# A change to a kernel

A Trainium2 kernel in raw Bass. Each change is traced through the code before it is run; then its result is given, and at the end why.

## The inputs

From the reference program:

~~~python
kernel_name = 'mk_conv_seq_d2_conv_nhwc256_r4_d8293d'
~~~

The reference program's inputs, by name, type and shape:

~~~text
x: float32 [16, 28, 28, 64]
L0_conv_ln1_g0: float32 [64]
L0_conv_ln1_b0: float32 [64]
L0_conv_qkv_w0: float32 [64, 192]
L0_conv_qkv_b0: float32 [192]
L0_conv_bias_tab0: float32 [169, 8]
L0_conv_proj_w0: float32 [64, 64]
L0_conv_proj_b0: float32 [64]
L0_conv_ln2_g0: float32 [64]
L0_conv_ln2_b0: float32 [64]
L0_conv_fc1_w0: float32 [64, 256]
L0_conv_fc1_b0: float32 [256]
L0_conv_fc2_w0: float32 [256, 64]
L0_conv_fc2_b0: float32 [64]
L0_conv_ln1_g1: float32 [64]
L0_conv_ln1_b1: float32 [64]
L0_conv_qkv_w1: float32 [64, 192]
L0_conv_qkv_b1: float32 [192]
L0_conv_bias_tab1: float32 [169, 8]
L0_conv_proj_w1: float32 [64, 64]
L0_conv_proj_b1: float32 [64]
L0_conv_ln2_g1: float32 [64]
L0_conv_ln2_b1: float32 [64]
L0_conv_fc1_w1: float32 [64, 256]
L0_conv_fc1_b1: float32 [256]
L0_conv_fc2_w1: float32 [256, 64]
L0_conv_fc2_b1: float32 [64]
L1_conv_gamma: float32 [1, 1, 1, 64]
L1_conv_beta: float32 [1, 1, 1, 64]
~~~

## The kernel

This version passes the check below. Parts that the changes do not touch are left out, as marked.

~~~python
import concourse.bass as bass
from concourse import mybir
from contextlib import ExitStack
F32 = mybir.dt.float32
F32R = mybir.dt.float32r
I32 = mybir.dt.int32
ACT = mybir.ActivationFunctionType
ALU = mybir.AluOpType
AX = mybir.AxisListType
IMAGES, SIDE, CH, HEADS, WS, SHIFT = 16, 28, 64, 8, 7, 3
HD = CH // HEADS
NTOK = WS * WS
WROW = SIDE // WS
PAIRS = IMAGES // 2
HALVES = 2 * PAIRS
WIN = 2 * WROW
TOK = WIN * NTOK
IMG_TOK = SIDE * SIDE
KROWS = 64 + NTOK
NROWS = 2 * NTOK
TILE = 4 * SIDE
TILES = IMG_TOK // TILE
PAIR_COLS = TILES * 128
LN_EPS = 1.001e-05
WH_EPS = 1e-05
WH_ITER = 5
GROUP = 16
THIRD = 3.0 / 8.0
MAGIC = float(0x5F3759DF)
NLINK = 8
TILES4 = 4
GWIN = WIN // 2
BANK = GWIN * 2 * NTOK
VECTORS = ['ln1_g', 'ln1_b', 'ln2_g', 'ln2_b', 'qkv_b', 'proj_b', 'fc2_b', 'fc1_b']
CON_AT, CON_COLS = {}, 0
# ... lines 36 to 40 left out
NRAW = 12 * CH
NVEC = 13
WGROUPS = ((0, 4), (4, 3))
XGROUPS = ((0, 1), (1, 4), (4, PAIRS))
def build(nc, x, par, gamma, beta, con, out):
    ctx = ExitStack()
    with ctx:
        def sb(name, shape, dt=F32):
            return ctx.enter_context(nc.sbuf_tensor(name, shape, dt))
        def sem(name):
            return ctx.enter_context(nc.semaphore(name))
        XW = [sb("XW0", [128, HALVES * TOK]), sb("XW1", [128, HALVES * TOK])]
# ... lines 53 to 56 left out
        XR = XW[0]
        conb = sb("conb", [128, CON_COLS])
        def con_view(name, rows=128):
            lo, n = CON_AT[name]
            return conb[0:rows, lo:lo + n]
# ... lines 62 to 83 left out
        G1, B1, G2, B2, QB, KB, VB, PB, F2B, FB = 0, 1, 2, 3, 4, 5, 6, 7, 8, 9
        vecb = sb("vecb", [128, 2, NVEC])
        P = []
# ... lines 87 to 103 left out
        kexp = sb("kexp", [128, 4, TOK])
        qexp = [sb(f"qexp{i}", [128, 4, TOK]) for i in range(2)]
        qsb = sb("qsb", [128, TOK])
        ksb = [sb(f"ksb{i}", [128, TOK]) for i in range(2)]
        vbd = [sb(f"vbd{i}", [KROWS, WIN * HEADS, 32]) for i in range(2)]
        nmax = sb("nmax", [KROWS, WIN, HEADS])
        nmaxw = sb("nmaxw", [KROWS, WIN, 2, HEADS], F32R)
# ... lines 111 to 114 left out
        dens = [nc.dram_tensor(f"dens{i}", (64, NTOK), F32, kind="Internal").ap() for i in range(2)]
# ... lines 116 to 138 left out
        psum = ctx.enter_context(nc.psum_tensor("psum", [128, 8, 512], F32))
        PS = [psum[:, i] for i in range(8)]
        SC = psum[:, 0:TILES4]
        bO, bA, bB, bX = PS[4], PS[5], PS[6], PS[7]
# ... lines 143 to 153 left out
        z_done, mz_done = sem("z_done"), sem("mz_done")
        w_link = sem("w_link")
        xc_ready, sq_done, var_ready, var_used, ln_link = (
            sem("xc_ready"), sem("sq_done"), sem("var_ready"), sem("var_used"), sem("ln_link"))
        xh_done, xl_done = sem("xh_done"), sem("xl_done")
        q_ready, k_ready, v_ready, s_ready, mxt_ready, st_ready, av_ready, proj_ready = (
            sem("q_ready"), sem("k_ready"), sem("v_ready"), sem("s_ready"), sem("mxt_ready"), sem("st_ready"),
            sem("av_ready"), sem("proj_ready"))
        q_done, k_done, v_done, exp_done, osb_done = (
            sem("q_done"), sem("k_done"), sem("v_done"), sem("exp_done"), sem("osb_done"))
        kexp_in, qexp_in = sem("kexp_in"), [sem(f"qexp_in{i}") for i in range(2)]
        max_done, nmaxw_done, rx_done, rec_done, res_done = (
            sem("max_done"), sem("nmaxw_done"), sem("rx_done"), sem("rec_done"), sem("res_done"))
# ... lines 167 to 173 left out
        relay_done = sem("relay_done")
        tt_ready, tt_done, cov_ready = sem("tt_ready"), sem("tt_done"), sem("cov_ready")
        w_pe, w_dve, w_pool = sem("w_pe"), sem("w_dve"), sem("w_pool")
        o_ready, o_done, s_out = sem("o_ready"), sem("o_done"), sem("s_out")
        def bias_of(p, table, blk, odd, grp, h4):
            t = p[table]
            rows = slice(0, KROWS)
            if table == "bn":
                rows, h4 = slice(64 * (h4 % 2), 64 * (h4 % 2) + NTOK), h4 // 2
            if blk:
                return t[rows, 1 if odd and grp else 0, h4, :, :]
            return t[rows, 0, h4, :, :].to_broadcast([rows.stop - rows.start, GWIN, 2 * NTOK])
        def xcols(blk, g):
            return XW[blk][:, bass.ds(g * TOK, TOK)]
        AHEAD = 3
        NSPLIT = HALVES - AHEAD
        NPREP = 6
        NCON, NPAR = 2, 3
        WSTEP = {n: i + 1 for i, n in enumerate(
# ... lines 193 to 195 left out
        PSTEP = {n: i + 1 for i, n in enumerate(
# ... lines 197 to 200 left out
        def _(sp):
            lo, n = CON_AT["ident"]
            sp.dma_start(conb[:, lo:lo + n], con["all"][:, lo:lo + n]).then_inc(s_ident, 16)
            for i, (b0, b1) in enumerate(XGROUPS):
                for b in range(b0, b1):
# ... lines 206 to 214 left out
            def spread_k(g1):
                sp.wait_ge(k_done, g1 + 1)
                if g1:
                    sp.wait_ge(s_ready, 2 * g1)
                for j in range(4):
                    sp.dma_start(kexp[j::4, j], ksb[g1 % 2][j::4, :]).then_inc(kexp_in, 16)
            def spread_q(g1):
                sp.wait_ge(q_done, g1 + 1)
                if g1 > 1:
                    sp.wait_ge(st_ready, 2 * (g1 - 1))
                for j in range(4):
                    sp.dma_start(qexp[g1 % 2][j::4, j], qsb[j::4, :]).then_inc(qexp_in[g1 % 2], 16)
            def gather(g, part):
                sp.wait_ge(osb_done, 2 * g + part + 1)
                if g:
                    sp.wait_ge(rec_done, 2 * g + part - 1)
                sp.dma_start(dpk[part][:, :], osb[part][HD::16, :].rearrange("q (j n) -> q j n", n=NTOK))\
                    .then_inc(den_in[part], 16)
            def to_rows(g, part):
                sp.wait_ge(rec_done, 2 * g + part + 1)
                if g:
                    sp.wait_ge(rec_in[part], 16 * g)
                sp.dma_start(dens[part], rpk[part][:, :]).then_inc(dens_in[part], 16)
            def from_rows(g, part):
                sp.wait_ge(dens_in[part], 16 * (g + 1))
                if g:
                    sp.wait_ge(att_done, 2 * g - 1 + part)
                sp.dma_start(rec[part][:, :], bass.AP(dens[part].tensor, 0, [[8 * NTOK, 8], [0, 16], [1, 8 * NTOK]]))\
                    .then_inc(rec_in[part], 16)
            sp.wait_ge(s_zero_x, 3)
            for blk in range(2):
                base = HALVES * blk
                for g1 in range(base, base + 2):
                    spread_k(g1)
                    spread_q(g1)
                for G in range(base, base + HALVES):
                    if G > base:
                        to_rows(G - 1, 0)
                        gather(G - 1, 1)
                        from_rows(G - 1, 0)
                        to_rows(G - 1, 1)
                        from_rows(G - 1, 1)
                    gather(G, 0)
                    if G + 2 < base + HALVES:
                        spread_k(G + 2)
                        spread_q(G + 2)
                G = base + HALVES - 1
                to_rows(G, 0)
                gather(G, 1)
                from_rows(G, 0)
                to_rows(G, 1)
                from_rows(G, 1)
            for b in range(PAIRS):
                sp.wait_ge(o_done, 2 * (b + 1))
                for w in range(2):
                    dst = out[b + PAIRS * w].rearrange("r q c -> (r q c)").rearrange("(p k) -> p k", p=TILE)
                    sp.dma_start(dst, pair_tok[b].rearrange("p (w k) -> p w k", w=2)[:, w, :]).then_inc(s_out, 16)
            sp.wait_ge(s_out, 16 * 2 * PAIRS)
        def pool_relay(pool, blk, b):
            src = XW[blk][:, bass.ds(b * 2 * TOK, 2 * TOK)].rearrange("p (i j r c) -> p i j r c", i=WROW, j=WROW, r=WS)
            if blk == 0:
# ... lines 276 to 306 left out
        def _(pool):
# ... lines 308 to 318 left out
            nc.gpsimd.memset(epsc[:, :], LN_EPS).then_inc(s_zero, 1)
            nc.gpsimd.memset(kexp[:, :, :], 0.0).then_inc(s_zero_x, 1)
            for i in range(2):
                nc.gpsimd.memset(qexp[i][:, :, :], 0.0).then_inc(s_zero_x, 1)
            pool.wait_ge(s_zero, 2)
            pool.wait_ge(s_zero_x, 3)
            for i in range(2):
                for w in range(2):
                    last = nc.gpsimd.memset(vbd[i][64 * w:64 * w + NTOK, :, 16 * w + HD:16 * w + HD + 1], 1.0)
            last.then_inc(s_zero, 1)
            def x_low(blk, g):
                pool.wait_ge(xh_done, NSPLIT * blk + g + 1)
                pool.wait_ge(xc_ready, HALVES * blk + g + AHEAD)
                nc.gpsimd.tensor_tensor(xl[:, :], xcols(blk, g + AHEAD), xh[:, :].bitcast(F32), ALU.subtract)\
                    .then_inc(xl_done, 1)
            def attn(g, part):
                pool.wait_ge(rec_in[part], 16 * (g + 1))
                pool.wait_ge(proj_ready, g)
                nc.gpsimd.tensor_tensor(
                    att[:, 4 * part:4 * part + 4, :], osb[part][:, :].rearrange("p (a n) -> p a n", a=4),
                    rec[part][:, :].rearrange("p (a n) -> p a n", a=4), ALU.mult).then_inc(att_done, 1)
            def step(base, g, first, split):
                if split:
                    x_low(base // HALVES, g)
                if not first:
                    attn(base + g - 1, 0)
                    attn(base + g - 1, 1)
            pool.wait_ge(s_con, 16 * NCON)
            for blk in range(2):
                base = HALVES * blk
                step(base, 0, True, True)
                step(base, 1, False, True)
                for it in range(1, PAIRS - 2):
                    for u in range(2):
                        step(base, it * 2 + u, False, True)
                for g in range(HALVES - 4, HALVES):
                    step(base, g, False, g + AHEAD < HALVES)
                attn(base + HALVES - 1, 0)
                attn(base + HALVES - 1, 1)
                if blk:
                    pool.wait_ge(w_dve, WSTEP["shift"])
                for it in range(0, PAIRS):
                    if blk == 0:
                        pool.wait_ge(mres_done, (it + 1) * 2)
                    pool_relay(pool, blk, it)
            pool.wait_ge(w_dve, WSTEP["trace"])
            nc.gpsimd.tensor_tensor(wcol[:, RSQ:RSQ + 1], wcol[:, TRACE:TRACE + 1], wcol[:, EXPO:EXPO + 1], ALU.pow)\
                .then_inc(w_pool, 1)
        @block.scalar
        def _(act):
# ... lines 369 to 371 left out
            act.dma_start(conb[:, mid:CON_COLS], con["all"][:, mid:CON_COLS]).then_inc(s_con, 16)
            act.dma_start(vecb[:, :, :].rearrange("p k v -> p (k v)"), par["vec"]).then_inc(s_par, 16)
            for k in range(2):
                act.dma_start(wraw[k], par["w"][k]).then_inc(s_par, 16)
# ... lines 376 to 379 left out
            def window_order(i):
                for b in range(*XGROUPS[i]):
                    dst = XW[0][:, b * IMG_TOK:(b + 1) * IMG_TOK]\
                        .rearrange("p (i j r c) -> p i r j c", i=WROW, j=WROW, r=WS)
                    for part, (t0, tn) in enumerate(WGROUPS):
                        n = 2 * b + part
                        act.wait_ge(s_tp, n + 1)
                        for t in range(tn):
                            src = PS[1 + n % 4][:, TILE * t:TILE * (t + 1)].rearrange("p (i r j) -> p i r j", i=WROW, r=WS)
                            last = nc.scalar.activation(dst[:, :, :, :, t0 + t], src, ACT.Copy)
                        last.then_inc(s_tpcp, 1)
            def square(g):
                act.wait_ge(xc_ready, g + 1)
                act.wait_ge(var_ready, g)
                nc.scalar.activation(sq[:, :], bX[:, 0:TOK], ACT.Square).then_inc(sq_done, 1)
            def variance(g, buf, first=False):
                act.wait_ge(var_ready, g + 1)
                if not first:
                    act.wait_ge(z_done, g - 1)
                nc.scalar.activation(lv[buf][:, :], bB[:, 0:TOK], ACT.Identity, bias=epsc[:, 0:1]).then_inc(var_used, 1)
            def x_high(blk, g):
                act.wait_ge(xc_ready, HALVES * blk + g + AHEAD)
                act.wait_ge(xl_done, NSPLIT * blk + g)
                nc.scalar.activation(xh[:, :], xcols(blk, g + AHEAD), ACT.Copy).then_inc(xh_done, 1)
            def evac_k(p, g1, buf, early=False):
                act.wait_ge(k_ready, g1 + 1)
                if not early:
                    act.wait_ge(st_ready, 2 * (g1 - 1))
                nc.scalar.activation(ksb[buf][:, :], bA[:, 0:TOK], ACT.Identity, bias=p["vec"][:, KB:KB + 1])\
                    .then_inc(k_done, 1)
            def evac_q(p, g1, buf, spread=None):
                act.wait_ge(q_ready, g1 + 1)
                act.wait_ge(s_ready, 2 * g1)
                if spread is not None:
                    act.wait_ge(qexp_in[1 - buf], 64 * spread)
                nc.scalar.activation(qsb[:, :], bB[:, 0:TOK], ACT.Identity, bias=p["vec"][:, QB:QB + 1])\
                    .then_inc(q_done, 1)
            def evac_v(g1, buf, prologue=False):
                act.wait_ge(v_ready, g1 + 1)
                if not prologue:
                    act.wait_ge(av_ready, 2 * (g1 - 1))
                for w in range(2):
                    nc.scalar.activation(vbd[buf][64 * w:64 * w + NTOK, :, 16 * w:16 * w + HD],
                                         bA[64 * w:64 * w + NTOK, :].rearrange("p (a d) -> p a d", d=HD),
                                         ACT.Copy).then_inc(v_done, 1)
            def expo(g, grp, first=False):
                act.wait_ge(st_ready, 2 * g + grp + 1)
                if not first:
                    act.wait_ge(av_ready, 2 * (g - 1) + grp + 1)
                for b in (0, 2):
                    nc.scalar.activation(pt[grp][:, b:b + 2, :], SC[0:KROWS, b:b + 2, 0:BANK], ACT.Exp)\
                        .then_inc(exp_done, 1)
            def o_copy(g, part, first=False):
                act.wait_ge(av_ready, 2 * g + part + 1)
                if not first:
                    act.wait_ge(att_done, 2 * (g - 1) + part + 1)
                nc.scalar.activation(osb[part][:, :], bO[:, 0:4 * NROWS], ACT.Copy).then_inc(osb_done, 1)
            def step(p, base, g, u, first, ahead, tail=None, pair=0):
                G = base + g
                f = first and base == 0
                expo(G, 0, f)
                if ahead > 1:
                    variance(G + 2, u)
                if not first:
                    o_copy(G - 1, 1, base == 0 and g == 1)
                if tail:
                    tail[0]()
                if ahead > 2:
                    x_high(base // HALVES, g)
                if ahead > 0:
                    evac_v(G + 1, 1 - u, f)
                expo(G, 1, f)
                if tail:
                    tail[1]()
                o_copy(G, 0, f)
                if ahead > 1:
                    evac_k(p, G + 2, u)
                    evac_q(p, G + 2, u, base // 2 + pair + 1)
                if ahead > 2:
                    square(G + 3)
            def start(p, base):
                evac_k(p, base, 0, True)
                evac_q(p, base, 0, base // 2 if base else None)
                evac_v(base, 0, True)
                if base:
                    square(base + 1)
                    act.wait_ge(mz_done, base)
                    variance(base + 1, 1)
                evac_k(p, base + 1, 1, True)
                evac_q(p, base + 1, 1, base // 2 + 1)
                square(base + 2)
            window_order(0)
# ... lines 472 to 477 left out
            window_order(2)
            act.wait_ge(s_tpcp, 2 * PAIRS)
            act.wait_ge(s_prep, NPREP)
            start(P[0], 0)
            for blk in range(2):
                base = HALVES * blk
                p = P[blk]
                if blk:
                    act.wait_ge(relay_done, 2)
                step(p, base, 0, 0, True, 3)
                if blk:
                    act.wait_ge(relay_done, PAIRS)
                step(p, base, 1, 1, False, 3)
                for it in range(1, PAIRS - 2):
                    for u in range(2):
                        step(p, base, it * 2 + u, u, False, 3, pair=it)
                def mstats(g, buf, first=False):
                    def msquare():
                        act.wait_ge(mxc, g + 1)
                        if not (blk == 0 and first and buf == 0):
                            act.wait_ge(mvar, g)
                        nc.scalar.activation(sq[:, :], mX[buf][:, 0:TOK], ACT.Square).then_inc(msq, 1)
                    def mvariance():
                        act.wait_ge(mvar, g + 1)
                        if first:
                            act.wait_ge(z_done, base + HALVES)
                        else:
                            act.wait_ge(mz_done, g - 1)
                        nc.scalar.activation(lv[buf][:, :], mV[:, 0:TOK], ACT.Identity, bias=epsc[:, 0:1])\
                            .then_inc(mvar_used, 1)
                    return msquare, mvariance
                def gelus(g, m, first=False):
                    for c in (2 * m, 2 * m + 1):
                        act.wait_ge(fc1_ready, 4 * g + c + 1)
                        if not first:
                            act.wait_ge(fc2_ready, g)
                        nc.scalar.activation(hid[c], mF1[c % 2][:, 0:TOK], ACT.Gelu,
                                             bias=p["vec"][:, FB + c:FB + c + 1]).then_inc(gelu_done, 1)
                def mstep(g, u, stats=None, first=False):
                    gelus(g, 0, first)
                    if stats:
                        stats[0]()
                    gelus(g, 1, first)
                    if stats:
                        stats[1]()
                def first_stats(u):
                    msquare, mvariance = mstats(base + u, u, True)
                    msquare()
                    mvariance()
# ... lines 527 to 538 left out
                    def next_variance():
                        act.wait_ge(mz_done, nxt - 1)
                        variance(nxt, 0, True)
# ... lines 542 to 558 left out
        def _(dve):
# ... lines 560 to 567 left out
            def chain(semaphore):
                count = [0]
                def link(ins):
                    count[0] += 1
                    ins.then_inc(semaphore, 1)
                    dve.wait_ge(semaphore, count[0])
                return link
            plink = chain(s_prep)
            def widen(k):
                for w in range(2):
                    r = slice(CH * w, CH * w + CH)
                    for lo, name in ((0, "wq"), (CH, "wk")):
                        last = nc.vector.tensor_copy(
                            P[k][name][r, :].rearrange("p (a w g) -> p a w g", w=2, g=2)[:, :, w, :],
                            wraw[k][r, lo:lo + CH].rearrange("p (a g) -> p a g", g=2))
                last.then_inc(s_wide, 1)
# ... lines 584 to 612 left out
            def table_copies(k):
                dve.wait_ge(s_turn, k + 1)
                for i in range(2):
                    r = slice(64 * i, 64 if i == 0 else KROWS)
                    nc.vector.tensor_copy(tabn[k][r, :].rearrange("p (j g m) -> p g j m", j=2, g=2),
                                          PS[0][r, 0:HEADS * NTOK].rearrange("p (m g j i) -> p i g j m", g=2, j=2, i=2)
                                          [:, i, :, :, ::-1])
                tlink(nc.vector.tensor_copy(tabt[k][:, :].rearrange("p (a g m) -> p g a m", a=TILES4, g=2),
                                            PS[5][0:KROWS, 0:HEADS * NTOK].rearrange("p (m g a) -> p g a m", g=2, a=TILES4)))
# ... lines 622 to 626 left out
                def windows(a, rows, banks=TILES4):
                    return a.rearrange("p (a b m) -> p a b m", a=banks, b=1).to_broadcast([rows, banks, n, 2 * NTOK])
                def heads(a, h=HEADS):
                    return a.rearrange("p (h m) -> p h m", h=h)
# ... lines 631 to 645 left out
                def ln(ins):
                    n[0] += 1
                    ins.then_inc(link, 1)
                    if n[0] in after:
                        after[n[0]]()
                    dve.wait_ge(link, NLINK * g + n[0])
# ... lines 652 to 662 left out
            def anorm(g, buf, after={}, first=False):
                norm(g, buf, bX, var_used, ln_link, z_done,
                     lambda: None if first else dve.wait_ge(v_ready, g - 1), after)
            def rowmax(g1, grp):
                dve.wait_ge(s_ready, 2 * g1 + grp + 1)
                for b in (0, 2):
                    nc.vector.tensor_reduce(
                        nmax[:, GWIN * grp:GWIN * grp + GWIN, :].rearrange("p w (g a) -> p a w g", g=2)[:, b:b + 2],
                        SC[0:KROWS, b:b + 2, 0:BANK].rearrange("p a (w g m) -> p a w g m", w=GWIN, g=2),
                        AX.X, ALU.max, negate=True).then_inc(max_done, 1)
            def split_max(g1):
                dve.wait_ge(max_done, 4 * (g1 + 1))
                dve.wait_ge(mxt_ready, g1)
                for w in range(2):
                    nc.vector.tensor_scalar(nmaxw[:, :, w, :], nmax[:, :, :], wmask[:, w:w + 1], None, ALU.mult)\
                        .then_inc(nmaxw_done, 1)
            def spread_max(g1):
                dve.wait_ge(mxt_ready, g1 + 1)
                dve.wait_ge(st_ready, 2 * g1)
                nc.vector.tensor_tensor(
                    rx[:, :, :], bB[:, 0:NTOK].rearrange("p (a n) -> p a n", a=1).to_broadcast([128, HEADS, NTOK]),
                    slot[:, :].rearrange("p (s a) -> p s a", a=1).to_broadcast([128, HEADS, NTOK]),
                    ALU.mult).then_inc(rx_done, 1)
            def recip(g, part, first=False):
                dve.wait_ge(den_in[part], 16 * (g + 1))
                if not first:
                    dve.wait_ge(dens_in[part], 16 * g)
                nc.vector.reciprocal(rpk[part][:, :], dpk[part][:, :]).then_inc(rec_done, 1)
            def residual(p, blk, base, g):
                dve.wait_ge(proj_ready, base + g + 1)
                nc.vector.scalar_tensor_tensor(xcols(blk, g), bA[:, 0:TOK], p["vec"][:, PB:PB + 1], xcols(blk, g),
                                               ALU.add, ALU.add).then_inc(res_done, 1)
            def step(p, blk, base, g, u, ahead):
                G = base + g
                first = g == 0
                if not first:
                    recip(G - 1, 0, blk == 0 and g == 1)
                def after_third():
                    if ahead > 0:
                        rowmax(G + 1, 0)
                    if not first:
                        recip(G - 1, 1, blk == 0 and g == 1)
                def after_sixth():
                    if ahead > 0:
                        rowmax(G + 1, 1)
                        split_max(G + 1)
                    if g > 1:
                        residual(p, blk, base, g - 2)
                if ahead > 1:
                    anorm(G + 2, u, {3: after_third, 6: after_sixth})
                else:
                    after_third()
                    after_sixth()
                if ahead > 0:
                    spread_max(G + 1)
            def start(base):
                if base:
                    dve.wait_ge(fc1_ready, 4 * base)
                    anorm(base + 1, 1, {3: lambda: rowmax(base, 0), 6: lambda: rowmax(base, 1)})
                else:
                    for grp in range(2):
                        rowmax(base, grp)
                split_max(base)
                spread_max(base)
# ... lines 727 to 743 left out
                def mnorm(g, buf, after={}, first=False):
                    norm(g, buf, mX[buf], mvar_used, mlink, mz_done,
                         lambda: dve.wait_ge(v_ready, base + HALVES) if first else dve.wait_ge(fc1_ready, 4 * (g - 1)),
                         after)
                def mresidual(g):
                    dve.wait_ge(fc2_ready, base + g + 1)
                    nc.vector.scalar_tensor_tensor(xcols(blk, g), mF2[:, 0:TOK], p["vec"][:, F2B:F2B + 1],
                                                   xcols(blk, g), ALU.add, ALU.add).then_inc(mres_done, 1)
# ... lines 752 to 796 left out
            def wdone(ins, name):
                ins.then_inc(w_dve, 1)
                done.append(name)
                assert WSTEP[name] == len(done)
                dve.wait_ge(w_dve, WSTEP[name])
            done = ["sum0", "shift"]
            N = float(IMAGES * IMG_TOK)
# ... lines 804 to 836 left out
            wdone(nc.vector.scalar_tensor_tensor(
                wfin[:, :].rearrange("p (w c) -> p w c", w=2), psig[:, 0, :].rearrange("p (w c) -> p w c", w=2),
                wcol[:, RSQ:RSQ + 1], gam[:, :].rearrange("p (a c) -> p a c", a=1).to_broadcast([128, 2, CH]),
                ALU.mult, ALU.mult), "wfin")
            dve.wait_ge(w_pe, PSTEP["bias"])
            wdone(nc.vector.tensor_copy(biasb[:, :], PS[6][0:TILE, 0:128]), "biasb")
            for b in range(PAIRS):
# ... lines 844 to 852 left out
        def _(pe):
            def mm(o, a, b, start=True, stop=True, **k):
                return nc.tensor.matmul(o, a, b, start=start, stop=stop, **k)
            def f_xc(blk, g):
                mm(bX[:, 0:TOK], centre[:, :], xcols(blk, g - HALVES * blk)).then_inc(xc_ready, 1)
            def f_xc_split(blk, g):
                pe.wait_ge(xl_done, NSPLIT * blk + g + 1)
                mm(bX[:, 0:TOK], centre_r[:, :], xh[:, :], True, False)
                mm(bX[:, 0:TOK], centre_r[:, :], xl[:, :], False, True).then_inc(xc_ready, 1)
            def f_var(g):
                pe.wait_ge(sq_done, g + 1)
                mm(bB[:, 0:TOK], avg64[:, :], sq[:, :]).then_inc(var_ready, 1)
            def f_qk(p, g1, buf):
                pe.wait_ge(z_done, g1 + 1)
                mm(bA[:, 0:TOK], p["wk"][:, :], z[buf][:, :]).then_inc(k_ready, 1)
                pe.wait_ge(rx_done, g1)
                mm(bB[:, 0:TOK], p["wq"][:, :], z[buf][:, :]).then_inc(q_ready, 1)
            def f_v(p, buf):
                for w in range(WIN):
                    for im in range(2):
                        r = slice(64 * im, 64 * im + 64)
                        last = mm(bA[64 * im:64 * im + NTOK, w * CH:(w + 1) * CH],
                                  z[buf][r, w * NTOK:(w + 1) * NTOK], p["wv2"][r, :])
                last.then_inc(v_ready, 1)
            def head_scores(still, moving, grp):
                for win in range(GWIN):
                    cols = slice((GWIN * grp + win) * NTOK, (GWIN * grp + win + 1) * NTOK)
                    for h4 in range(TILES4):
                        r = slice(32 * h4, 32 * h4 + 32)
                        for w in range(2):
                            last = mm(SC[64 * w:64 * w + NTOK, h4, 2 * NTOK * win:2 * NTOK * (win + 1)],
                                      still[r, cols], moving[r, 2 * w:2 * w + 2, cols], False, win == GWIN - 1)
                return last
            def scores(p, blk, odd, g1, grp, free=None):
                for h4 in range(TILES4):
                    if free and h4 % 2 == 0:
                        pe.wait_ge(*free(h4 // 2))
                    mm(SC[0:KROWS, h4, 0:BANK], dup_r[64 * (h4 % 2):64 * (h4 % 2) + NTOK, 0:KROWS], bias_of(p, "bn", blk, odd, grp, h4),
                       True, False)
                if grp == 0:
                    pe.wait_ge(kexp_in, 64 * (g1 + 1))
                    pe.wait_ge(q_done, g1 + 1)
                head_scores(qsb, kexp, grp).then_inc(s_ready, 1)
            def maxt(g1):
                pe.wait_ge(nmaxw_done, 2 * (g1 + 1))
                mm(bB[:, 0:50], nmaxw[:, :, :, :].rearrange("p a w h -> p (a w h)"), fold_r[:, :])\
                    .then_inc(mxt_ready, 1)
            def scores_t(p, blk, odd, g, grp, buf, pair, free=None):
                if grp == 0:
                    pe.wait_ge(rx_done, g + 1)
                for h4 in range(TILES4):
                    if free and h4 % 2 == 0:
                        pe.wait_ge(*free(h4 // 2))
                    mm(SC[0:KROWS, h4, 0:BANK], dup_r[0:KROWS, 0:KROWS], bias_of(p, "bt", blk, odd, grp, h4), True, False)
                    mm(SC[0:KROWS, h4, 0:BANK], sel_r[:, TILES4 * grp + h4, 0:KROWS],
                       rx[:, :, :].rearrange("p s n -> p (s n)"), False, False)
                if grp == 0:
                    pe.wait_ge(qexp_in[buf], 64 * (PAIRS * blk + pair + 1))
                head_scores(ksb[buf], qexp[buf], grp).then_inc(st_ready, 1)
            def pv(g, grp, buf, first=False):
                pe.wait_ge(exp_done, 4 * g + 2 * grp + 2)
                if grp == 0:
                    pe.wait_ge(v_done, 2 * g + 2)
                if not first:
                    pe.wait_ge(osb_done, 2 * g + grp)
                for win in range(GWIN):
                    for hg in range(2):
                        for h4 in range(TILES4):
                            c0 = (2 * win + hg) * NTOK
                            last = mm(bO[32 * h4:32 * h4 + 32, c0:c0 + NTOK],
                                      vbd[buf][:, (GWIN * grp + win) * HEADS + 4 * hg + h4, :],
                                      pt[grp][:, h4, c0:c0 + NTOK])
                last.then_inc(av_ready, 1)
            def proj(p, g):
                pe.wait_ge(att_done, 2 * g + 2)
                for hh in range(2):
                    last = mm(bA[:, 0:TOK], p["wph"][:, hh, :], att[:, :, hh * NTOK:(hh + 1) * NTOK], hh == 0, hh == 1)
                last.then_inc(proj_ready, 1)
            def step(p, blk, g, u, ahead, tail=None, pair=0):
                G = HALVES * blk + g
                first = g == 0
                nb = 1 - u
                scores_t(p, blk, u, G, 0, u, pair, None if first else lambda i: (exp_done, 4 * G - 1 + i))
                if ahead > 1:
                    pe.wait_ge(q_done, G + 2)
                    f_var(G + 2)
                if not first:
                    pv(G - 1, 1, nb)
                if ahead > 0:
                    scores(p, blk, nb, G + 1, 0, lambda i: (exp_done, 4 * G + 1 + i))
                    f_v(p, nb)
                    scores(p, blk, nb, G + 1, 1, lambda i: (max_done, 4 * G + 5 + i))
                if tail:
                    tail[0]()
                if g > 1:
                    pe.wait_ge(v_done, 2 * G + 4 if ahead > 0 else 2 * G + 2)
                    proj(p, G - 2)
                scores_t(p, blk, u, G, 1, u, pair,
                         (lambda i: (max_done, 4 * G + 7 + i)) if ahead > 0 else lambda i: (exp_done, 4 * G + 1 + i))
                if tail:
                    tail[1]()
                pv(G, 0, u, first and blk == 0)
                if ahead > 0:
                    if ahead > 1:
                        pe.wait_ge(var_used, G + 3)
                    maxt(G + 1)
                if ahead > 1:
                    if g > 1:
                        pe.wait_ge(res_done, G - 1)
                    else:
                        pe.wait_ge(v_done, 2 * G + 4)
                    f_qk(p, G + 2, u)
                if ahead > 2:
                    f_xc_split(blk, g)
            def start(blk):
                base, p = HALVES * blk, P[blk]
                pe.wait_ge(k_done, base + 1)
                f_v(p, 0)
                if blk:
                    f_xc(blk, base + 1)
                    pe.wait_ge(q_done, base + 1)
                    f_var(base + 1)
                pe.wait_ge(s_btab, blk + 1)
                if blk:
                    pe.wait_ge(mres_done, base)
                scores(p, blk, 0, base, 0)
                scores(p, blk, 0, base, 1, lambda i: (max_done, 4 * base + 1 + i))
                if blk:
                    pe.wait_ge(var_used, base + 2)
                pe.wait_ge(q_done, base + 1)
                maxt(base)
                pe.wait_ge(v_done, 2 * base + 2)
                f_qk(p, base + 1, 1)
                if blk:
                    pe.wait_ge(relay_done, 2)
                f_xc(blk, base + 2)
            def to_channels(i):
                pe.wait_ge(s_xin[i], 16 * 2 * (XGROUPS[i][1] - XGROUPS[i][0]))
                for b in range(*XGROUPS[i]):
                    src = pair_tok[b].rearrange("p (t k) -> p t k", k=128)
                    for part, (t0, tn) in enumerate(WGROUPS):
                        n = 2 * b + part
                        if n >= 4:
                            pe.wait_ge(s_tpcp, n - 3)
                        for t in range(tn):
                            last = nc.tensor.transpose(PS[1 + n % 4][:, TILE * t:TILE * (t + 1)], src[:, t0 + t, :],
                                                       ident[0:TILE, 0:TILE])
                        last.then_inc(s_tp, 1)
# ... lines 1001 to 1050 left out
            for blk in range(2):
                base = HALVES * blk
                p = P[blk]
                def m_xc(g, buf, first=False):
                    if not first:
                        pe.wait_ge(mz_done, base + g - 1)
                    mm(mX[buf][:, 0:TOK], centre[:, :], xcols(blk, g)).then_inc(mxc, 1)
                def m_var(g, first=False):
                    pe.wait_ge(msq, base + g + 1)
                    if not first:
                        pe.wait_ge(mvar_used, base + g)
                    mm(mV[:, 0:TOK], avg64[:, :], sq[:, :]).then_inc(mvar, 1)
                def fc1(g, c, buf, first):
                    if c == 0:
                        pe.wait_ge(mz_done, base + g + 1)
                    if not (first and c < 2):
                        pe.wait_ge(gelu_done, 4 * (base + g) + c - 1)
                    mm(mF1[c % 2][:, 0:TOK], p["f1"][:, c, :], z[buf][:, :]).then_inc(fc1_ready, 1)
                def fc2(g, c, first):
                    if c == 0 and not first:
                        pe.wait_ge(mres_done, base + g)
                    pe.wait_ge(gelu_done, 4 * (base + g) + c + 1)
                    last = mm(mF2[:, 0:TOK], p["f2"][:, c, :], hid[c], c == 0, c == 3)
                    if c == 3:
                        last.then_inc(fc2_ready, 1)
# ... lines 1076 to 1092 left out
                def mstats(g, u):
                    return [lambda: m_xc(g, u), lambda: m_var(g)]
                step(p, blk, 0, 0, 3)
                if blk:
                    pe.wait_ge(relay_done, PAIRS)
                step(p, blk, 1, 1, 3)
                for it in range(1, PAIRS - 2):
                    for u in range(2):
# ... lines 1101 to 1103 left out
                G = base + HALVES - 1
# ... lines 1105 to 1109 left out
                def late_proj(g):
                    pe.wait_ge(res_done, g)
                    proj(p, g)
                def shift_sum():
                    if blk:
                        pe.wait_ge(w_dve, WSTEP["sum0"])
                        pe.wait_ge(osb_done, 4 * HALVES)
                        mm(PS[4][:, 0:1], dup[:, :], wcol[:, SUM0:SUM0 + 1]).then_inc(w_pe, 1)
# ... lines 1118 to 1123 left out
                    def next_xc():
                        pe.wait_ge(relay_done, 1)
                        pe.wait_ge(mvar_used, HALVES)
                        f_xc(1, HALVES)
                    def next_var():
                        pe.wait_ge(mz_done, HALVES - 1)
                        f_var(HALVES)
# ... lines 1131 to 1136 left out
            def moments(b, part):
                t0, tn = WGROUPS[part]
                pe.wait_ge(tt_done, 2 * b + part + 1)
                for t in range(tn):
                    for w in range(2):
                        last = mm(PS[7][CH * w:CH * w + CH, 0:CH + 1], tsb[part][:, t, w, 0:CH], tsb[part][:, t, w, :],
                                  b == 0 and part == 0 and t == 0, b == PAIRS - 1 and part == 1 and t == tn - 1)
                last.then_inc(cov_ready, 1)
# ... lines 1145 to 1235 left out
def kernel(**inputs):
# ... lines 1237 to 1241 left out
    def put(name, a):
        a = _np.ascontiguousarray(a)
        arrays[name] = a
        return nc.dram_tensor(name, a.shape, mybir.dt.from_np(a.dtype), kind="ExternalInput").ap()
    x = put("x_dram", inputs["x"])
    def param(name, k):
        return _np.asarray(inputs[f"L0_conv_{name}{k}"])
# ... lines 1249 to 1264 left out
    out = nc.dram_tensor("out_dram", (IMAGES, SIDE, SIDE, CH), F32, kind="ExternalOutput").ap()
# ... lines 1266 to 1269 left out
~~~

## The check

Each version is built for the chip and then run in the instruction-level simulator with its race detector on. The run must end, and the outputs must be finite and agree with the reference within bounds. A version can fail by a data race, a semaphore race, a deadlock, NaN or inf, wrong values, a read of memory that it has not written, or a refusal by the build. The simulator fills memory that was never written with NaN and refuses most reads of bytes that still belong to an earlier tile.

## Change 1, to the kernel above

~~~diff
--- before.py
+++ after.py
@@ -104,7 +104,7 @@
         kexp = sb("kexp", [128, 4, TOK])
         qexp = [sb(f"qexp{i}", [128, 4, TOK]) for i in range(2)]
         qsb = sb("qsb", [128, TOK])
-        ksb = [sb(f"ksb{i}", [128, TOK]) for i in range(2)]
+        ksb = [sb(f"ksb{i}", [128, TOK]) for i in range(3)]
         vbd = [sb(f"vbd{i}", [KROWS, WIN * HEADS, 32]) for i in range(2)]
         nmax = sb("nmax", [KROWS, WIN, HEADS])
         nmaxw = sb("nmaxw", [KROWS, WIN, 2, HEADS], F32R)
@@ -186,7 +186,7 @@
         def xcols(blk, g):
             return XW[blk][:, bass.ds(g * TOK, TOK)]
         AHEAD = 3
-        NSPLIT = HALVES - AHEAD
+        NSPLIT = HALVES - AHEAD - 1
         NPREP = 6
         NCON, NPAR = 2, 3
         WSTEP = {n: i + 1 for i, n in enumerate(
@@ -217,7 +217,7 @@
                 if g1:
                     sp.wait_ge(s_ready, 2 * g1)
                 for j in range(4):
-                    sp.dma_start(kexp[j::4, j], ksb[g1 % 2][j::4, :]).then_inc(kexp_in, 16)
+                    sp.dma_start(kexp[j::4, j], ksb[g1 % 3][j::4, :]).then_inc(kexp_in, 16)
             def spread_q(g1):
                 sp.wait_ge(q_done, g1 + 1)
                 if g1 > 1:
@@ -249,15 +249,15 @@
                     spread_q(g1)
                 for G in range(base, base + HALVES):
                     if G > base:
+                        gather(G - 1, 1)
                         to_rows(G - 1, 0)
-                        gather(G - 1, 1)
                         from_rows(G - 1, 0)
                         to_rows(G - 1, 1)
                         from_rows(G - 1, 1)
-                    gather(G, 0)
                     if G + 2 < base + HALVES:
                         spread_k(G + 2)
                         spread_q(G + 2)
+                    gather(G, 0)
                 G = base + HALVES - 1
                 to_rows(G, 0)
                 gather(G, 1)
@@ -327,7 +327,7 @@
                     last = nc.gpsimd.memset(vbd[i][64 * w:64 * w + NTOK, :, 16 * w + HD:16 * w + HD + 1], 1.0)
             last.then_inc(s_zero, 1)
             def x_low(blk, g):
-                pool.wait_ge(xh_done, NSPLIT * blk + g + 1)
+                pool.wait_ge(xh_done, NSPLIT * blk + g)
                 pool.wait_ge(xc_ready, HALVES * blk + g + AHEAD)
                 nc.gpsimd.tensor_tensor(xl[:, :], xcols(blk, g + AHEAD), xh[:, :].bitcast(F32), ALU.subtract)\
                     .then_inc(xl_done, 1)
@@ -337,22 +337,17 @@
                 nc.gpsimd.tensor_tensor(
                     att[:, 4 * part:4 * part + 4, :], osb[part][:, :].rearrange("p (a n) -> p a n", a=4),
                     rec[part][:, :].rearrange("p (a n) -> p a n", a=4), ALU.mult).then_inc(att_done, 1)
-            def step(base, g, first, split):
-                if split:
-                    x_low(base // HALVES, g)
-                if not first:
+            def step(base, g):
+                if g:
                     attn(base + g - 1, 0)
                     attn(base + g - 1, 1)
+                if g + 1 + AHEAD < HALVES:
+                    x_low(base // HALVES, g + 1)
             pool.wait_ge(s_con, 16 * NCON)
             for blk in range(2):
                 base = HALVES * blk
-                step(base, 0, True, True)
-                step(base, 1, False, True)
-                for it in range(1, PAIRS - 2):
-                    for u in range(2):
-                        step(base, it * 2 + u, False, True)
-                for g in range(HALVES - 4, HALVES):
-                    step(base, g, False, g + AHEAD < HALVES)
+                for g in range(HALVES):
+                    step(base, g)
                 attn(base + HALVES - 1, 0)
                 attn(base + HALVES - 1, 1)
                 if blk:
@@ -398,14 +393,16 @@
                     act.wait_ge(z_done, g - 1)
                 nc.scalar.activation(lv[buf][:, :], bB[:, 0:TOK], ACT.Identity, bias=epsc[:, 0:1]).then_inc(var_used, 1)
             def x_high(blk, g):
+                if blk:
+                    act.wait_ge(relay_done, (g + AHEAD) // 2 + 1)
                 act.wait_ge(xc_ready, HALVES * blk + g + AHEAD)
-                act.wait_ge(xl_done, NSPLIT * blk + g)
+                act.wait_ge(xl_done, NSPLIT * blk + g - 1)
                 nc.scalar.activation(xh[:, :], xcols(blk, g + AHEAD), ACT.Copy).then_inc(xh_done, 1)
-            def evac_k(p, g1, buf, early=False):
+            def evac_k(p, g1, early=False):
                 act.wait_ge(k_ready, g1 + 1)
                 if not early:
-                    act.wait_ge(st_ready, 2 * (g1 - 1))
-                nc.scalar.activation(ksb[buf][:, :], bA[:, 0:TOK], ACT.Identity, bias=p["vec"][:, KB:KB + 1])\
+                    act.wait_ge(st_ready, 2 * (g1 - 2))
+                nc.scalar.activation(ksb[g1 % 3][:, :], bA[:, 0:TOK], ACT.Identity, bias=p["vec"][:, KB:KB + 1])\
                     .then_inc(k_done, 1)
             def evac_q(p, g1, buf, spread=None):
                 act.wait_ge(q_ready, g1 + 1)
@@ -438,34 +435,35 @@
                 G = base + g
                 f = first and base == 0
                 expo(G, 0, f)
-                if ahead > 1:
+                if first:
                     variance(G + 2, u)
-                if not first:
+                else:
                     o_copy(G - 1, 1, base == 0 and g == 1)
                 if tail:
                     tail[0]()
-                if ahead > 2:
-                    x_high(base // HALVES, g)
                 if ahead > 0:
                     evac_v(G + 1, 1 - u, f)
+                if ahead > 2:
+                    square(G + 3)
+                    variance(G + 3, 1 - u)
+                if ahead > 1:
+                    evac_k(p, G + 2, f)
+                    evac_q(p, G + 2, u, base // 2 + pair + 1)
+                if g + 1 + AHEAD < HALVES:
+                    x_high(base // HALVES, g + 1)
                 expo(G, 1, f)
                 if tail:
                     tail[1]()
                 o_copy(G, 0, f)
-                if ahead > 1:
-                    evac_k(p, G + 2, u)
-                    evac_q(p, G + 2, u, base // 2 + pair + 1)
-                if ahead > 2:
-                    square(G + 3)
             def start(p, base):
-                evac_k(p, base, 0, True)
+                evac_k(p, base, True)
                 evac_q(p, base, 0, base // 2 if base else None)
                 evac_v(base, 0, True)
                 if base:
                     square(base + 1)
                     act.wait_ge(mz_done, base)
                     variance(base + 1, 1)
-                evac_k(p, base + 1, 1, True)
+                evac_k(p, base + 1, True)
                 evac_q(p, base + 1, 1, base // 2 + 1)
                 square(base + 2)
             window_order(0)
@@ -482,11 +480,7 @@
             for blk in range(2):
                 base = HALVES * blk
                 p = P[blk]
-                if blk:
-                    act.wait_ge(relay_done, 2)
                 step(p, base, 0, 0, True, 3)
-                if blk:
-                    act.wait_ge(relay_done, PAIRS)
                 step(p, base, 1, 1, False, 3)
                 for it in range(1, PAIRS - 2):
                     for u in range(2):
@@ -695,25 +689,21 @@
             def step(p, blk, base, g, u, ahead):
                 G = base + g
                 first = g == 0
-                if not first:
+                if first:
+                    anorm(G + 2, u, {3: lambda: rowmax(G + 1, 0)})
+                else:
                     recip(G - 1, 0, blk == 0 and g == 1)
-                def after_third():
                     if ahead > 0:
                         rowmax(G + 1, 0)
-                    if not first:
-                        recip(G - 1, 1, blk == 0 and g == 1)
-                def after_sixth():
-                    if ahead > 0:
-                        rowmax(G + 1, 1)
-                        split_max(G + 1)
-                    if g > 1:
-                        residual(p, blk, base, g - 2)
-                if ahead > 1:
-                    anorm(G + 2, u, {3: after_third, 6: after_sixth})
-                else:
-                    after_third()
-                    after_sixth()
+                    recip(G - 1, 1, blk == 0 and g == 1)
+                if g > 1:
+                    residual(p, blk, base, g - 2)
                 if ahead > 0:
+                    rowmax(G + 1, 1)
+                    split_max(G + 1)
+                if ahead > 2:
+                    anorm(G + 3, 1 - u, {4: lambda: spread_max(G + 1)})
+                elif ahead > 0:
                     spread_max(G + 1)
             def start(base):
                 if base:
@@ -856,16 +846,19 @@
             def f_xc(blk, g):
                 mm(bX[:, 0:TOK], centre[:, :], xcols(blk, g - HALVES * blk)).then_inc(xc_ready, 1)
             def f_xc_split(blk, g):
-                pe.wait_ge(xl_done, NSPLIT * blk + g + 1)
+                pe.wait_ge(xl_done, NSPLIT * blk + g)
                 mm(bX[:, 0:TOK], centre_r[:, :], xh[:, :], True, False)
                 mm(bX[:, 0:TOK], centre_r[:, :], xl[:, :], False, True).then_inc(xc_ready, 1)
             def f_var(g):
                 pe.wait_ge(sq_done, g + 1)
                 mm(bB[:, 0:TOK], avg64[:, :], sq[:, :]).then_inc(var_ready, 1)
-            def f_qk(p, g1, buf):
+            def f_qk(p, g1, buf, var=None):
                 pe.wait_ge(z_done, g1 + 1)
                 mm(bA[:, 0:TOK], p["wk"][:, :], z[buf][:, :]).then_inc(k_ready, 1)
-                pe.wait_ge(rx_done, g1)
+                if var is None:
+                    pe.wait_ge(rx_done, g1)
+                else:
+                    pe.wait_ge(var_used, var)
                 mm(bB[:, 0:TOK], p["wq"][:, :], z[buf][:, :]).then_inc(q_ready, 1)
             def f_v(p, buf):
                 for w in range(WIN):
@@ -908,7 +901,7 @@
                        rx[:, :, :].rearrange("p s n -> p (s n)"), False, False)
                 if grp == 0:
                     pe.wait_ge(qexp_in[buf], 64 * (PAIRS * blk + pair + 1))
-                head_scores(ksb[buf], qexp[buf], grp).then_inc(st_ready, 1)
+                head_scores(ksb[g % 3], qexp[buf], grp).then_inc(st_ready, 1)
             def pv(g, grp, buf, first=False):
                 pe.wait_ge(exp_done, 4 * g + 2 * grp + 2)
                 if grp == 0:
@@ -933,37 +926,49 @@
                 first = g == 0
                 nb = 1 - u
                 scores_t(p, blk, u, G, 0, u, pair, None if first else lambda i: (exp_done, 4 * G - 1 + i))
-                if ahead > 1:
+                if first:
                     pe.wait_ge(q_done, G + 2)
                     f_var(G + 2)
-                if not first:
+                else:
                     pv(G - 1, 1, nb)
                 if ahead > 0:
+                    pe.wait_ge(k_done, G + 2)
+                    f_v(p, nb)
                     scores(p, blk, nb, G + 1, 0, lambda i: (exp_done, 4 * G + 1 + i))
-                    f_v(p, nb)
+                if ahead > 2:
+                    pe.wait_ge(z_done, G + 3)
+                    if first:
+                        if blk:
+                            pe.wait_ge(relay_done, AHEAD // 2 + 1)
+                        f_xc(blk, G + AHEAD)
+                    else:
+                        f_xc_split(blk, g)
+                if g > 1:
+                    pe.wait_ge(v_done, 2 * G + 4 if ahead > 0 else 2 * G + 2)
+                    proj(p, G - 2)
+                if ahead > 0:
                     scores(p, blk, nb, G + 1, 1, lambda i: (max_done, 4 * G + 5 + i))
                 if tail:
                     tail[0]()
-                if g > 1:
-                    pe.wait_ge(v_done, 2 * G + 4 if ahead > 0 else 2 * G + 2)
-                    proj(p, G - 2)
-                scores_t(p, blk, u, G, 1, u, pair,
-                         (lambda i: (max_done, 4 * G + 7 + i)) if ahead > 0 else lambda i: (exp_done, 4 * G + 1 + i))
-                if tail:
-                    tail[1]()
-                pv(G, 0, u, first and blk == 0)
-                if ahead > 0:
-                    if ahead > 1:
+                if ahead > 2:
+                    if first:
                         pe.wait_ge(var_used, G + 3)
-                    maxt(G + 1)
+                    f_var(G + 3)
                 if ahead > 1:
                     if g > 1:
                         pe.wait_ge(res_done, G - 1)
                     else:
                         pe.wait_ge(v_done, 2 * G + 4)
-                    f_qk(p, G + 2, u)
-                if ahead > 2:
-                    f_xc_split(blk, g)
+                    f_qk(p, G + 2, u, G + 4 if ahead > 2 else None)
+                scores_t(p, blk, u, G, 1, u, pair,
+                         (lambda i: (max_done, 4 * G + 7 + i)) if ahead > 0 else lambda i: (exp_done, 4 * G + 1 + i))
+                if tail:
+                    tail[1]()
+                if ahead > 0:
+                    if ahead > 1:
+                        pe.wait_ge(q_done, G + 3)
+                    maxt(G + 1)
+                pv(G, 0, u, first and blk == 0)
             def start(blk):
                 base, p = HALVES * blk, P[blk]
                 pe.wait_ge(k_done, base + 1)
@@ -1093,8 +1098,6 @@
                 def mstats(g, u):
                     return [lambda: m_xc(g, u), lambda: m_var(g)]
                 step(p, blk, 0, 0, 3)
-                if blk:
-                    pe.wait_ge(relay_done, PAIRS)
                 step(p, blk, 1, 1, 3)
                 for it in range(1, PAIRS - 2):
                     for u in range(2):
~~~

### Trace

1. The diff, hunk by hunk.
   - `ksb` grows from 2 to 3 buffers, and `evac_k`, `spread_k` and `scores_t` index it modulo 3. The `evac_k` wait becomes `st_ready >= 2 * (g1 - 2)`.
   - `NSPLIT` goes from 13 to 12, and the `x_high`, `x_low` and `f_xc_split` waits shift by one.
   - SP moves `gather(G - 1, 1)` before `to_rows` and `gather(G, 0)` after the spreads.
   - Pool's `step` runs attn first, then `x_low(g + 1)`.
   - ACT's `step` moves square, variance, `evac_k`, `evac_q` and `x_high` before `expo(G, 1)`. The bulk `relay_done` waits go.
   - DVE's `step` runs `anorm(G + 3)` with `spread_max(G + 1)` inside it.
   - PE's `step` moves `f_xc`, `f_var(G + 3)` and `f_qk(G + 2)` ahead of `scores_t(G, 1)` and `maxt(G + 1)`, and `f_qk` gains `var`.

2. Constants: HALVES = 16, PAIRS = 8, TOK = 392. The third `ksb` costs 1568 bytes per partition. The full SBUF total cannot be formed because allocations are left out.

3. Does the `ksb` rotation hold? `evac_k` for g1 overwrites slot g1 % 3, last used by g1 - 3. Its last reader is `scores_t(g1 - 3, 1)`, which raises `st_ready` to 2(g1 - 2), exactly the new wait. The other reader is the `spread_k(g1 - 3)` DMA. Its completion is waited on by `kexp_in >= 64 * (g1 - 2)` in PE's `scores(g1 - 3, 0)`, far upstream. Early calls: G = 0 evacuates g1 = 2 into fresh slot 2. In block 1, g1 = 16 and 17 follow a completed block 0. The rotation closes.

4. Split counts. `x_high` and `x_low` run with argument 1..12 (g = 0..11), which is 12 per block. `f_xc_split(g)` runs for nonzero g with ahead 3, so g = 1..12. It waits `xl_done >= 12 * blk + g`, and `x_low(g)` makes count 12 * blk + g. `x_high(g)` waits `xl_done >= 12 * blk + g - 1`, the previous low part. Both wait `xc_ready >= 16 * blk + g + 3`, so the previous split's matmuls have finished reading `xh` and `xl`. These counts agree.

5. Removed relay waits. In block 1 `x_high(1, g)` reads half g + 3, pair (g + 3) // 2, and waits for that pair plus one. `f_xc(1, 19)` reads half 3 and waits `relay_done >= 2`. Later split matmuls inherit the order through `xh_done` and `xl_done`. The increments inside `pool_relay` are left out, but the block-1 start uses one per pair.

6. First step, G = 0, on all engines. PE: `scores_t(0, 0)`, `q_done >= 2`, `f_var(2)`, `k_done >= 2`, `f_v`, `scores(1, 0)`, then `z_done >= 3`. ACT supplies `expo(0, 0)` and `variance(2)`, and DVE runs `anorm(2)` with `rowmax(1, 0)` inside, which needs `s_ready >= 3`, already issued on PE. `f_xc(3)` then overwrites bX after its reader is done.
   - `scores(1, 1)` takes max_done 5 and 6 from that rowmax.
   - ACT's `square(3)` feeds `f_var(3)`; `var_used >= 3` protects bB.
   - `f_qk(2)` has var = 4, so its bB write waits for `variance(3)`, which PE's `f_var(3)` has already fed.
   - DVE's `rowmax(1, 1)` and `split_max(1)` give `nmaxw_done` 4 for `maxt(1)`. `anorm(3)` needs `v_ready >= 2` and `var_used >= 4`. Its callback `spread_max(1)` waits `mxt_ready >= 2`, and PE reaches `maxt(1)` without needing `z_done` 4. No cycle appears.

7. Middle trip, G = 4. bB: `rx_done >= 5` in `scores_t(4, 0)` covers `spread_max(4)`. Then `f_var(7)`, q of 6 after `var_used >= 8`, and `maxt(5)` after `q_done >= 7`. bA: `k_done >= 6`, then `f_v`, then proj after `v_done >= 12`, then k after `res_done >= 3`. Each reader is waited on. z slot 1 is rewritten by `anorm(7)` after `v_ready >= 6`, the last read of z(5). The ahead-3 steps run.

8. qsb under early `evac_q`: at G = 1, `evac_q(3)` waits `qexp_in[0] >= 64`, while `spread_q(2)` reaches 128. Is that DMA read ordered? The printed chain is `gather(0, 0)` queued after `spread_q(2)`, then `recip(0, 0)`, `rowmax(2, 0)`, `scores(2, 1)`, `s_ready >= 6`. The Trainium skill's DMA page says completion on one issuing queue is not FIFO, so this link rests on queue behaviour only. The old order rested on a similar link, through `from_rows(0, 0)` and `att_done` before `o_copy(1, 0)`. It remains a possible race.

9. Late steps. The calls after g = 11 are partly left out, but f_qk must make indices up to 15 while the split count stops at g = 12. Thus g = 13 runs with ahead = 2: `ahead > 1` asks for `f_qk(15)`, and ahead 3 would ask for a nonexistent x half 16. There `f_qk(p, G + 2, u, G + 4 if ahead > 2 else None)` passes None.

10. With None, `f_qk` executes `pe.wait_ge(rx_done, g1)` with g1 = 15. `rx_done` gets one increment per `spread_max`, so 15 requires `spread_max(14)`. On entry only indices 0..13 have run, giving 14. `spread_max(14)` waits `mxt_ready >= 15`, which only `maxt(14)` supplies. In the new PE `step`, `maxt(G + 1)` = `maxt(14)` stands after `f_qk` and after `scores_t(13, 1)`. PE is one instruction stream, so it cannot reach `maxt(14)` while blocked. Previously `maxt(G + 1)` came before `f_qk`, so the same wait could be met.

11. Could another increment lift `rx_done`? Its only printed producer is `spread_max`, once per index. `start` has the None form too, but `maxt(base)` precedes `f_qk(base + 1)` there, so `rx_done >= base + 1` is reachable. Only the ahead-2 step closes the cycle.

12. Ranking: the cycle at block 0, g = 13 is PE on `rx_done >= 15`, DVE on `mxt_ready >= 15`, and `maxt(14)` behind PE's wait. It holds on every schedule. The qsb ordering of step 8 is only possible and leans on a link like the one used before. The expected failure is a hang.

Verdict before the run: it deadlocks (chance of passing: 3 in 100).

### Result

The version failed with a data race.

~~~text
RaceCondition: Single-core race (core 0)
WRITE(qsb) without proper synchronization with prior op READ(qsb) that updates qexp_in0 to 80, but this WRITE only waited on qexp_in0 >= 64. The prior op is SDMA packets on HWDGE queue of SP (qSPDynamicHW) engines 0,1,2,3,4,5,6,7,8,9,10,11,12,13,14,15 (#51 on engine 0).
Prior Instruction I-113 :  SP DMACopy wait:S[st_ready]>=2 out=[dt.float32@qexp0_set:[[6272, 32], [1, 392]]] in=[dt.float32@qsb_set:[[1568, 32], [1, 392]]] queue=qSPDynamicHW mode=Copy oob_is_err=True cce_op=AluOpType.bypass single_packet=False ant_dge_precooked=False  update:S[qexp_in0]+=16
Current Instruction I-1934 : ACT Activation wait:S[qexp_in0]>=64 out=[dt.float32@qsb_set:[[392, 128], [1, 392]]] in=[dt.float32@psum_set+3072:[[4096, 128], [1, 392]], dt.float32@vecb_set+4:[[26, 128], [1, 1]], 1, 0] func=ActivationFunctionType.Identity  update:S[q_done]++1
~~~

## Why change 1 failed

Another version passed the same check. Against the failing version:

~~~diff
--- before.py
+++ after.py
@@ -448,7 +448,7 @@
                     variance(G + 3, 1 - u)
                 if ahead > 1:
                     evac_k(p, G + 2, f)
-                    evac_q(p, G + 2, u, base // 2 + pair + 1)
+                    evac_q(p, G + 2, u, (G + 1) // 2 + 1)
                 if g + 1 + AHEAD < HALVES:
                     x_high(base // HALVES, g + 1)
                 expo(G, 1, f)
@@ -852,13 +852,10 @@
             def f_var(g):
                 pe.wait_ge(sq_done, g + 1)
                 mm(bB[:, 0:TOK], avg64[:, :], sq[:, :]).then_inc(var_ready, 1)
-            def f_qk(p, g1, buf, var=None):
+            def f_qk(p, g1, buf, free=None):
                 pe.wait_ge(z_done, g1 + 1)
                 mm(bA[:, 0:TOK], p["wk"][:, :], z[buf][:, :]).then_inc(k_ready, 1)
-                if var is None:
-                    pe.wait_ge(rx_done, g1)
-                else:
-                    pe.wait_ge(var_used, var)
+                pe.wait_ge(*(free or (rx_done, g1)))
                 mm(bB[:, 0:TOK], p["wq"][:, :], z[buf][:, :]).then_inc(q_ready, 1)
             def f_v(p, buf):
                 for w in range(WIN):
@@ -959,7 +956,7 @@
                         pe.wait_ge(res_done, G - 1)
                     else:
                         pe.wait_ge(v_done, 2 * G + 4)
-                    f_qk(p, G + 2, u, G + 4 if ahead > 2 else None)
+                    f_qk(p, G + 2, u, (var_used, G + 4) if ahead > 2 else (rx_done, G + 1))
                 scores_t(p, blk, u, G, 1, u, pair,
                          (lambda i: (max_done, 4 * G + 7 + i)) if ahead > 0 else lambda i: (exp_done, 4 * G + 1 + i))
                 if tail:
~~~

`evac_q(3)` rewrites `qsb` while the four DMAs of `spread_q(2)` may still be reading it. Those DMAs raise `qexp_in[0]` from 64 to 128 (the message names the one reaching 80). At G = 1, u = 1, pair = 0, `base // 2 + pair + 1` is 1, so ACT waits only for 64, which `spread_q(0)` already gave. In the printed calls every odd G is one spread short; even G counts right.

In the passing kernel `evac_q` stood after `o_copy(1, 0)`, whose `att_done` wait leads through `from_rows(0, 0)` to `to_rows(0, 0)`. That DMA is issued after `spread_q(2)` and has 64 rows, so likely k = 16. The change moved `evac_q` ahead of that. What is left runs through `gather(0, 0)`, whose source `osb[part][HD::16, :]` has 8 partitions, so k is at most 8, while the message lists 16 engines for the spread.

The rule is from the Trainium skill's DMA page: a completed DMA says nothing about an earlier one's other engines. `(G + 1) // 2 + 1` gives 2, a wait for 128, and cures it. By that page a chip is exposed too: engines 8 to 15 could send overwritten q into `qexp[0]`. Not run on a chip.

The trace in hindsight. Step 8 found this pair, then left it as "a possible race" because "The old order rested on a similar link". Engine counts were never compared: 8 source rows in `gather` against 64 in `to_rows`. It also set a wait of 64 beside a final 128 without calling the count one short, which `base // 2 + pair + 1` at odd G shows.

Step 12 then put the hang first, although the race comes at G = 1 and the hang only at G = 13. A missing order is a fault on any timing for a race detector.

The second fault of steps 10 and 11 holds on recount, given the ahead of 2 that step 9 infers for g = 13 (that call is left out): `rx_done >= 15` needs `spread_max(14)`, which needs `maxt(14)`, placed after `f_qk` on PE. It was not run, as the race stopped the simulation first. The passing version does not have it: `(rx_done, G + 1)` asks for 14, and the new `free` argument carries it.

To carry over. When a buffer's rewrite moves earlier, recount its DMA semaphore wait for both odd and even trips. Where order instead rests on a later DMA of the same queue, compare how many engines each DMA uses.
